# A change to a kernel

A Trainium2 kernel in raw Bass. Each change is traced through the code before it is run; then its result is given, and at the end why.

## The inputs

The reference program's inputs, by name, type and shape:

~~~text
x: float32 [32, 64, 256]
cond_1024: float32 [32, 256]
mask_BxS_ik0: int32 [32, 64]
L0_cond_norm_w: float32 [256]
L0_cond_scale_w: float32 [256, 256]
L0_cond_scale_b: float32 [256]
L0_cond_shift_w: float32 [256, 256]
L0_cond_shift_b: float32 [256]
L0_cond_qkv_w: float32 [768, 256]
L0_cond_proj_w: float32 [256, 256]
L0_cond_proj_b: float32 [256]
L0_cond_mlp_w1: float32 [2048, 256]
L0_cond_mlp_b1: float32 [2048]
L0_cond_mlp_w2: float32 [256, 1024]
L0_cond_mlp_b2: float32 [256]
~~~

## The kernel

This version passes the check below. Parts that the changes do not touch are left out, as marked.

~~~python
from contextlib import ExitStack
import concourse.bass as bass
from concourse import mybir
F32 = mybir.dt.float32
F32R = mybir.dt.float32r
I32 = mybir.dt.int32
ALU = mybir.AluOpType
ACT = mybir.ActivationFunctionType
AX_X = mybir.AxisListType.X
P = 128
BATCH, SEQ, C = 32, 64, 256
HEADS = 16
D = C // HEADS
F = 4 * C
TILES = 4
GTOK = TILES * P
GROUPS = BATCH * SEQ // GTOK
BT = P // SEQ
BG = TILES * BT
NT = GROUPS * TILES
CK = C // P
HC = HEADS // CK
FJ = F // P
PAIRS = HEADS // 2
ROWS = 4
R = P // ROWS
# ... lines 27 to 35 left out
W_STARTS = (0, WCH, *range(W1_AT, W_COLS, WCH))
W_ENDS = W_STARTS[1:] + (W_COLS,)
W_CHUNKS = len(W_STARTS)
W_LO_DVE = (7,)
SCALE_B, SHIFT_B, NORM_W, MLP_B1 = 0, CK, 2 * CK, 3 * CK
VEC_COLS = 3 * CK + 2 * FJ
def block_kernel(nc, x, cond_t, mask, weights, proj_w, mod_w, vecs, rows, out):
    x_v = x.rearrange("(g t p) c -> g p t c", g=GROUPS, t=TILES)
    out_v = out.rearrange("(n p) c -> n p c", p=P)
    with ExitStack() as ctx:
        def sb(name, shape, dt=F32):
            return ctx.enter_context(nc.sbuf_tensor(name, shape, dt))
# ... lines 48 to 55 left out
        vec = sb("vec", [P, VEC_COLS])
        proj_b = sb("proj_b", [P, C])
        mlp_b2 = sb("mlp_b2", [P, C])
        ident = sb("ident", [P, P])
# ... lines 60 to 63 left out
        row_pair = sb("row_pair", [P, BT * CK])
# ... lines 65 to 70 stand in the diff
        mask_is = sb("mask_is", [P, SEQ])
# ... lines 72 to 76 left out
        x_in = sb("x_in", [P, TILES, C])
        x_nrm = sb("x_nrm", [P, TILES, C])
# ... lines 79 to 81 left out
        x_inv = sb("x_inv", [P, TILES])
# ... lines 83 to 89 left out
        h1_hi = sb("h1_hi", [P, CK, GTOK], F32R)
        h1_lo = sb("h1_lo", [P, CK, GTOK], F32R)
# ... lines 92 to 95 left out
        s_max = sb("s_max", [P, 2, HEADS])
        m_hl = sb("m_hl", [P, ROWS, R], F32R)
        m_t = sb("m_t", [P, P], F32R)
        s_sb = sb("s_sb", [P, 2, HEADS * SEQ])
        mask_add = sb("mask_add", [P, NT, SEQ])
        v_diag = sb("v_diag", [P, TILES, PAIRS, BT, 2, D])
# ... lines 102 to 108 left out
        g_lo = sb("g_lo", [P, FJ, GTOK], F32R)
        gate_tanh = w_raw[:, :, 0:GTOK]
# ... lines 111 to 117 stand in the diff
        ps_a = ps("ps_a", [P, ROWS, 512])
        ps_c = ps("ps_c", [P, 2, 512])
        ps_m = ps("ps_m", [P, 2, 512])
# ... lines 121 to 125 left out
        first_o = ps_c[:, :, 0:P].rearrange("p b (c q) -> p b c q", c=CK)
        first_sum = ps_c[:, :, P:2 * P].rearrange("p b (c q) -> p b c q", c=CK)
# ... lines 128 to 134 stand in the diff
        mask_loaded, mod_loaded = sem("mask_loaded"), sem("mod_loaded")
# ... lines 136 to 139 left out
        consts_built, mask_step, mod_step = sem("consts_built"), sem("mask_step"), sem("mod_step")
        exp_tab_done, exp_tab_ready = sem("exp_tab_done"), sem("exp_tab_ready")
        cond_silu, mod_done, heads_ready = sem("cond_silu"), sem("mod_done"), sem("heads_ready")
        zeroed = sem("zeroed")
        half_b1_ready, cond_tanh_done = sem("half_b1_ready"), sem("cond_tanh_done")
        x_loaded, x_squared, x_powed = sem("x_loaded"), sem("x_squared"), sem("x_powed")
        x_inverted, x_normed, x_biased = sem("x_inverted"), sem("x_normed"), sem("x_biased")
        xt_done, h1_scaled, h1_full = sem("xt_done"), sem("h1_scaled"), sem("h1_full")
        h1_hi_done, h1_lo_done = sem("h1_hi_done"), sem("h1_lo_done")
        k_done, k_copied, q_done, q_copied = sem("k_done"), sem("k_copied"), sem("q_done"), sem("q_copied")
        first_s_done, first_max_done = sem("first_s_done"), sem("first_max_done")
        max_hi, max_split = sem("max_hi"), sem("max_split")
        maxt_done, maxt_copied = sem("maxt_done"), sem("maxt_copied")
        st_done, first_exp_done = sem("st_done"), sem("first_exp_done")
        mask_tab_done, mask_tab_copied = sem("mask_tab_done"), sem("mask_tab_copied")
        s_done, s_masked, max_done = sem("s_done"), sem("s_masked"), sem("max_done")
        max_subtracted, exp_done = sem("max_subtracted"), sem("exp_done")
        pt_done, pt_first, pt_second = sem("pt_done"), sem("pt_first"), sem("pt_second")
        vdiag_zeroed, vdiag_built, sum_done = sem("vdiag_zeroed"), sem("vdiag_built"), sem("sum_done")
        v_done, v_copied = sem("v_done"), sem("v_copied")
        pv_done = sem("pv_done")
# ... lines 161 to 171 left out
        ps_m_read = sem("ps_m_read")
# ... lines 173 to 175 left out
        def wait_w_lo(eng, s):
            if s in W_LO_DVE:
                eng.wait_ge(w_lo_dve, W_LO_DVE.index(s) + 1)
            else:
                eng.wait_ge(w_lo_pool, s + 1 - sum(v <= s for v in W_LO_DVE))
        last_banks = [ps_a[:, 2, 0:C], ps_a[:, 3, 0:C], ps_c[:, 0, 0:C], ps_c[:, 1, 0:C]]
        def v_bank(g, t):
            return (ps_m if is0(g) else ps_c)[:, t // 2, (t % 2) * C:(t % 2 + 1) * C]
# ... lines 184 to 231 left out
        def _(pe):
# ... lines 233 to 239 left out
            def keep_warm(n, bank=ps_c):
                for _ in range(n):
                    pe.matmul(bank[:, 1, 3 * P:4 * P], ident[:], ident[:], start=True, stop=True)
            def modulation():
                pe.wait_ge(cond_silu, 1)
                pe.wait_ge(mod_loaded, 16)
                for s in range(2):
# ... lines 247 to 251 left out
                    last.then_inc(mod_done, 1)
            def exp_table():
                pe.wait_ge(mask_step, 5)
                for b in range(BT):
                    rows_ = slice(b * SEQ, (b + 1) * SEQ)
                    mine = ident[0:BATCH, 0:BATCH].rearrange("s (n b) -> s b n", b=BT)[:, b, :]
                    pe.matmul(ps_c[rows_, 0, 0:NT], mask_bias[0:BATCH, :], mine, start=True, stop=True)
# ... lines 259 to 276 stand in the diff
                for t in range(TILES):
                    pe.wait_ge(x_normed, TILES * g + t + 1)
                    for c in range(CK):
                        last = pe.transpose(bank[:, c, t * P:(t + 1) * P], x_nrm[:, t, c * P:(c + 1) * P], ident[:])
                        if t == TILES - 1:
                            last.then_inc(xt_done, 1)
            def k_proj(g, chunks=range(CK)):
                pe.wait_ge(h1_lo_done, CK * g + CK)
                if g == 1:
                    pe.wait_ge(h1_scaled, 2 * CK)
# ... lines 287 to 297 stand in the diff
                    if is0(g):
                        pe.wait_ge(ps_m_read, 1)
                    else:
                        pe.wait_ge(h2_scaled, CK * g)
                    product(v_bank(g, t), h1, wv, slice(t * P, (t + 1) * P), slice(0, C), CK).then_inc(v_done, 1)
            def first_scores(n):
                if n == 0:
# ... lines 305 to 311 stand in the diff
                        s = r * R + BT * n + b
                        pe.matmul(ps_a[:, r, b * P:(b + 1) * P], ident_r[row_tile(r), s:s + 1].broadcast_to([R, P]),
                                  mask_row[row_tile(r), :].unsqueeze(1).broadcast_to([R, CK, SEQ]),
                                  start=(b == 0), stop=False)
                for c in range(CK):
                    for b in range(BT):
                        for r in range(ROWS):
                            at = slice(t * P + b * SEQ, t * P + (b + 1) * SEQ)
                            last = pe.matmul(ps_a[:, r, b * P + c * SEQ:b * P + (c + 1) * SEQ],
                                             by_head[row_tile(r), c, BT * t + b].rearrange("p h q -> p (h q)"),
                                             plain[row_tile(r), c, at], start=False,
                                             stop=(c == CK - 1 and b == BT - 1))
# ... lines 324 to 332 stand in the diff
                                  sel[row_tile(r), c].rearrange("p b k -> p (b k)"), m_t[row_tile(r), :],
                                  start=(c == 0), stop=False)
                for c in range(CK):
                    for b in range(BT):
                        for r in range(ROWS):
                            at = slice(t * P + b * SEQ, t * P + (b + 1) * SEQ)
# ... lines 339 to 369 left out
            def scores(g, t):
# ... lines 371 to 374 left out
                if a > 0:
                    pe.wait_ge(s_masked, a)
                for c in range(CK):
                    for b in range(BT):
                        for r in range(ROWS):
                            at = slice(t * P + b * SEQ, t * P + (b + 1) * SEQ)
# ... lines 381 to 384 left out
                last.then_inc(s_done, 1)
# ... lines 386 to 392 stand in the diff
                for half in range(2):
                    for r in (2 * half, 2 * half + 1):
                        for c in range(CK):
                            at = (2 * r + c) * P
                            last = pe.transpose(ps_spt[:, 4 * r + 2 * c:4 * r + 2 * c + 2, 1, :], s_sb[:, t % 2, at:at + P], ident[:])
                    last.then_inc(pt_done, 1)
            def p_times_v(g, t):
                n = TILES * g + t
                a = n - TILES
# ... lines 402 to 408 stand in the diff
                        last = pe.matmul(ps_sum[row_tile(r), c, :], head_ones[:].rearrange("p h d -> p (h d)"),
                                         p_t[:, r // 2, 2 * (r % 2) + c, :], start=True, stop=True)
# ... lines 411 to 413 left out
                for c in range(CK):
                    for b in range(BT):
                        at = slice(b * SEQ, (b + 1) * SEQ)
# ... lines 417 to 421 left out
            def projection(g, t):
                n = TILES * g + t
                pe.wait_ge(o_done, n + 1)
                if is0(n):
                    pe.wait_ge(pr_loaded, 16)
                for k in range(CK):
                    last = pe.matmul(ps_proj, o_t[:, k, :], w_pr[:, k, :], start=(k == 0), stop=(k == CK - 1))
                last.then_inc(proj_done, 1)
            def x1_transposed(g):
                pe.wait_ge(x1_normed, TILES * g + TILES)
                pe.wait_ge(x1_done, TILES * g + TILES)
                for c in range(CK):
                    for t in range(TILES):
                        last = pe.transpose(ps_c[:, c, t * P:(t + 1) * P], x1_nrm[:, t, c * P:(c + 1) * P], ident[:])
                    last.then_inc(x1t_done, 1)
            def mlp_gate(m, j, bank=ps_m, ahead=0):
# ... lines 438 to 443 stand in the diff
                    pe.wait_ge(gate_read, n - ahead)
                product(bank[:, 0, :], w1, h2, slice(j * P, (j + 1) * P), slice(0, GTOK), CK).then_inc(gate_done, 1)
            def mlp_up(m, j, bank=ps_m, ahead=0):
                n = FJ * m + j
                if j > ahead:
                    pe.wait_ge(up_read, n - ahead)
                product(bank[:, 1, :], w1, h2, slice(F + j * P, F + (j + 1) * P), slice(0, GTOK), CK)\
                    .then_inc(up_done, 1)
# ... lines 452 to 484 left out
                                last.then_inc(down_done, 1)
# ... lines 486 to 535 stand in the diff
                    mlp_down(m, 1)
# ... lines 537 to 551 left out
            pe.wait_ge(ident_ready, 2)
# ... lines 553 to 559 stand in the diff
            wait_w_lo(pe, 1)
            v_proj(0, range(TILES))
# ... lines 562 to 569 stand in the diff
            last = GROUPS - 1
# ... lines 571 to 574 left out
        def _(act):
# ... lines 576 to 581 left out
            def w_split_hi(s):
                act.wait_ge(w_loaded[s % 2], 16 * (s // 2 + 1))
                at, end = W_STARTS[s], W_ENDS[s]
                act.activation(w_hi[:, at:end], w_raw[:, s % 2, 0:end - at], ACT.Copy).then_inc(w_hi_done, 1)
# ... lines 586 to 593 left out
            def x_norms(g, tiles=range(TILES)):
                act.wait_ge(x_inverted, g + 1)
                act.wait_ge(x_squared, TILES * g + TILES)
                for t in tiles:
                    act.activation(x_nrm[:, t, :], x_in[:, t, :], ACT.Copy, scale=x_inv[:, t:t + 1])\
                        .then_inc(x_normed, 1)
            def h1_parts(g):
                if not is0(g):
                    act.wait_ge(v_done, TILES * g)
# ... lines 603 to 612 stand in the diff
                for c in range(CK):
                    act.wait_ge(k_done, c + 1)
                    act.activation(plain[:, c, :], k_bank(0, c), ACT.Copy).then_inc(k_copied, 1)
# ... lines 616 to 622 left out
            def first_v_copy():
                act.wait_ge(zeroed, 2)
                for t in range(TILES):
                    act.wait_ge(v_done, t // 2 * 2 + 2)
                    act.activation(v_m[:, t, :, 0:4:3, :], v_bank(0, t).rearrange("p (j h d) -> p j h d", j=PAIRS, h=2),
# ... lines 628 to 634 stand in the diff
                    act.wait_ge(exp_tab_ready, 1)
                elif n >= 2:
# ... lines 637 to 669 stand in the diff
            def p_first(g, t):
                n = TILES * g + t
                act.wait_ge(pv_done, n)
                act.wait_ge(pt_done, 2 * (n - TILES) + 1)
                act.activation(p_t[:, 0].rearrange("p j (h q) -> p (j h) q", q=SEQ), ps_spt[:, 0:8, 1, :], ACT.Copy)\
                    .then_inc(pt_first, 1)
            def x1_squares(g, t):
                n = TILES * g + t
                act.wait_ge(x1_done, n + 1)
                if not is0(g):
                    act.wait_ge(x1t_done, CK * g)
                act.activation(x1_nrm[:, t, :], x1[:, t, :], ACT.Square, scale=1.0 / 16.0,
                               accum_out=x1_ssq[:, t:t + 1]).then_inc(x1_squared, 1)
            def x1_norm(g, t):
                act.wait_ge(x1_inverted, TILES * g + t + 1)
                act.wait_ge(x1_squared, TILES * g + t + 1)
                act.activation(x1_nrm[:, t, :], x1[:, t, :], ACT.Copy, scale=x1_inv[:, t:t + 1])\
                    .then_inc(x1_normed, 1)
# ... lines 688 to 693 stand in the diff
                act.activation(gate[:, j % 2, :], bank[:, 0, :], ACT.Identity, bias=half_b1[:, j:j + 1], scale=0.5)\
                    .then_inc(gate_read, 1)
            def g_first(m, j):
                n = FJ * m + j
# ... lines 698 to 705 stand in the diff
                    if t > 0:
                        x1_squares(g, t - 1)
# ... lines 708 to 753 stand in the diff
                x1_squares(g, TILES - 1)
                x1_norm(g, TILES - 1)
                if more:
                    k_copy(g + 1)
# ... lines 758 to 775 stand in the diff
            for g in range(1, GROUPS - 1):
# ... lines 777 to 787 left out
        def _(pool):
# ... lines 789 to 804 left out
            def subtract_max(g, t):
                pool.wait_ge(max_done, TILES * (g - 1) + t + 1)
                s_v = s_sb[:, t % 2, :].rearrange("p (h k) -> p h k", h=HEADS)
                pool.tensor_tensor(s_v, s_v, s_max[:, t % 2, :].unsqueeze(2).broadcast_to([P, HEADS, SEQ]),
                                   ALU.subtract).then_inc(max_subtracted, 1)
# ... lines 810 to 821 left out
            def g_second(m, j):
                pool.wait_ge(g_hi_done, FJ * m + j + 1)
                pool.tensor_tensor(g_lo[:, j, :], gate[:, j % 2, :], g_hi[:, j, :].bitcast(F32), ALU.subtract)\
                    .then_inc((g_lo_even, g_lo_odd)[j % 2], 1)
            def w_split_lo(s):
                pool.wait_ge(w_hi_done, s + 1)
                cols = slice(W_STARTS[s], W_ENDS[s])
                raw = w_raw[:, s % 2, 0:W_ENDS[s] - W_STARTS[s]]
                pool.tensor_tensor(w_lo[:, cols], raw, w_hi[:, cols].bitcast(F32), ALU.subtract)\
                    .then_inc(w_lo_pool, 1)
# ... lines 832 to 841 left out
            def v_cleared(t):
                pool.wait_ge(pv_done, t + 1)
# ... lines 844 to 863 stand in the diff
                    x_bias(g + 1)
# ... lines 865 to 875 stand in the diff
# ... lines 876 to 882 left out
        def _(dve):
# ... lines 884 to 921 left out
            def w_split_lo(s):
                dve.wait_ge(w_hi_done, s + 1)
                cols = slice(W_STARTS[s], W_ENDS[s])
                raw = w_raw[:, s % 2, 0:W_ENDS[s] - W_STARTS[s]]
                dve.tensor_tensor(w_lo[:, cols], raw, w_hi[:, cols].bitcast(F32), ALU.subtract)\
                    .then_inc(w_lo_dve, 1)
            def cond_silu_():
                dve.wait_ge(cond_tanh_done, 1)
                dve.scalar_tensor_tensor(out=cond[:], in0=cond_tanh[:], scalar=1.0, in1=cond[:], op0=ALU.add,
                                         op1=ALU.mult).then_inc(mod_step, 1)
# ... lines 932 to 967 stand in the diff
            def adaln1(g, bank=ps_a):
                if isinstance(g, int) and g < 2:
                    pass
# ... lines 971 to 978 stand in the diff
                adaln(g, ps_c, x1t_done, h2_scaled, h2_full)
# ... lines 980 to 992 stand in the diff
                dve.wait_ge(pv_done, n + 1)
# ... lines 994 to 1000 left out
            def scores_masked(g, t):
                n = TILES * g + t
                a = n - TILES
                if a < 2:
                    dve.wait_ge(pv_done, 3 + a)
                    dve.wait_ge(mask_tab_copied, 2)
                else:
                    dve.wait_ge(pt_done, 2 * a - 2)
                dve.wait_ge(s_done, a + 1)
                dve.scalar_tensor_tensor(out=heads(s_sb[:, t % 2, :]), in0=ps_spt[:, :, 0, :],
                                         scalar=exp_tab[:, 1, n:n + 1],
                                         in1=mask_add[:, n, :].unsqueeze(1).broadcast_to([P, HEADS, SEQ]),
                                         op0=ALU.mult, op1=ALU.add).then_inc(s_masked, 1)
            def scores_max(g, t):
                a = TILES * (g - 1) + t
                dve.wait_ge(s_masked, a + 1)
                dve.tensor_reduce(s_max[:, t % 2, :], heads(s_sb[:, t % 2, :]), AX_X, ALU.max).then_inc(max_done, 1)
            def p_second(g, t):
                n = TILES * g + t
                dve.wait_ge(pv_done, n)
                dve.wait_ge(pt_done, 2 * (n - TILES) + 2)
                dve.tensor_copy(p_t[:, 1].rearrange("p j (h q) -> p (j h) q", q=SEQ), ps_spt[:, 8:16, 1, :])\
                    .then_inc(pt_second, 1)
            def normalise_o(g, t):
                n = TILES * g + t
                inv = sum_inv[:].rearrange("p (c q) -> p c q", c=CK)
                dve.wait_ge(sum_done, n - TILES + 1)
                dve.reciprocal(inv, ps_sum).then_inc(sum_inverted, 1)
                dve.wait_ge(pv_done, n + 1)
                dve.wait_ge(sum_inverted, n + 1)
                dve.wait_ge(proj_done, n)
                dve.tensor_tensor(o_t[:], ps_o, inv, ALU.mult).then_inc(o_done, 1)
# ... lines 1033 to 1039 left out
            def x_clamp(g):
                if not is0(g):
                    dve.wait_ge(x_normed, TILES * g)
                dve.wait_ge(x_powed, g + 1)
                dve.tensor_scalar(x_inv[:], x_pow[:], 1.0 / EPS, None, ALU.min).then_inc(x_inverted, 1)
# ... lines 1045 to 1058 left out
            def gated(m, j):
                n = FJ * m + j
                dve.wait_ge(up_read, n + 1)
                dve.scalar_tensor_tensor(out=gate[:, j % 2, :], in0=gate_tanh[:, j % 2, :], scalar=1.0,
                                         in1=gate[:, j % 2, :], op0=ALU.add, op1=ALU.mult).then_inc(g_done, 1)
            def g_second(m, j):
                dve.wait_ge(g_hi_done, FJ * m + j + 1)
                dve.tensor_tensor(g_lo[:, j, :], gate[:, j % 2, :], g_hi[:, j, :].bitcast(F32), ALU.subtract)\
                    .then_inc((g_lo_even, g_lo_odd)[j % 2], 1)
            def y_add(m, t, bank=None):
                n = TILES * m + t
                dve.wait_ge(down_done, n + 1)
# ... lines 1071 to 1077 stand in the diff
                        x1_add(g, t - 1)
                    if 0 < t < TILES - 1:
# ... lines 1080 to 1121 stand in the diff
                if more:
# ... lines 1123 to 1137 left out
                if more:
                    scores_masked(g + 1, 1)
# ... lines 1140 to 1146 stand in the diff
            masks()
            dve.tensor_scalar(half_b1[:], vec[:, MLP_B1:MLP_B1 + FJ], 0.5, None, ALU.mult).then_inc(half_b1_ready, 1)
# ... lines 1149 to 1193 left out
~~~

## The check

Each version is built for the chip and then run in the instruction-level simulator with its race detector on. The run must end, and the outputs must be finite and agree with the reference within bounds. A version can fail by a data race, a semaphore race, a deadlock, NaN or inf, wrong values, a read of memory that it has not written, or a refusal by the build. The simulator fills memory that was never written with NaN and refuses most reads of bytes that still belong to an earlier tile.

## Change 1, to the kernel above

~~~diff
--- before.py
+++ after.py
@@ -65,6 +65,7 @@
         sel = sb("sel", [P, CK, BT, SEQ], F32R)
         neg_half = sb("neg_half", [P, TILES])
         cond = sb("cond", [P, CK, BATCH])
+        scale_b1 = sb("scale_b1", [P, CK])
         scale_w = sb("scale_w", [P, CK, BATCH])
         shift = sb("shift", [P, CK, BATCH])
         mask_raw = sb("mask_raw", [P, SEQ], I32)
@@ -111,7 +112,7 @@
         p_t = w_raw[:, :, GTOK:2 * GTOK].rearrange("p f (j q) -> p f j q", q=P)
         first_p = s_sb[:].rearrange("p i (r c h q) -> p i r c h q", r=ROWS, c=CK, h=2)
         v_m = v_diag[:].rearrange("p t j b h d -> p t j (b h) d")
-        first_max = s_max[:, 0, :].rearrange("p (r j) -> p r j", r=ROWS)
+        first_max = s_max[:].rearrange("p i (r j) -> p i r j", r=ROWS)
         cond_tanh = y[:, 0, 0:CK * BATCH].rearrange("p (k b) -> p k b", k=CK)
         table_warm = y[:, 1, 0:1]
         mod_sb = s_sb[:, 1, :].rearrange("p (s k n) -> p s k n", s=2, k=CK)
@@ -128,7 +129,7 @@
         ps_o = ps_c[:, 0, 0:CK * P].rearrange("p (c q) -> p c q", c=CK)
         ps_sum = ps_c[:, 1, 0:CK * P].rearrange("p (c q) -> p c q", c=CK)
         ps_proj = ps_c[:, 0, 2 * P:2 * P + C]
-        ps_max = ps_a[:, 0, 2 * P:3 * P]
+        max_at = lambda n: ps_c[:, 1, 2 * P:3 * P] if n < 2 else ps_m[:, 0, 0:P]
         ps_spt = ps_a[:].rearrange("p r (a w k) -> p (r a) w k", a=4, w=2)
         PARTS = ((0, 0), (0, 1), (1, 0))
         vec_loaded, rows_loaded, cond_loaded = sem("vec_loaded"), sem("rows_loaded"), sem("cond_loaded")
@@ -259,18 +260,18 @@
                     last = pe.matmul(ps_c[rows_, 0, NT:2 * NT], seq_scale[0:BATCH, :].broadcast_to([BATCH, SEQ]), mine,
                                      start=True, stop=True)
                 last.then_inc(exp_tab_done, 1)
-            def mask_table():
+            def mask_table(i):
                 pe.wait_ge(v_copied, TILES)
-                for n in range(NT):
+                for k in range(NT // 2):
                     for b in range(BT):
-                        at = n % (NT // 2) * SEQ
-                        last = pe.matmul(ps_m[b * SEQ:(b + 1) * SEQ, n // (NT // 2), at:at + SEQ],
-                                         ident[0:BATCH, BT * n + b:BT * n + b + 1].broadcast_to([BATCH, SEQ]),
+                        seq = BT * (i * (NT // 2) + k) + b
+                        last = pe.matmul(ps_m[b * SEQ:(b + 1) * SEQ, i, k * SEQ:(k + 1) * SEQ],
+                                         ident[0:BATCH, seq:seq + 1].broadcast_to([BATCH, SEQ]),
                                          mask_bias[0:BATCH, :], start=True, stop=True)
                 last.then_inc(mask_tab_done, 1)
             def x_transposed(g, bank=ps_a):
                 if bank is ps_m:
-                    pe.wait_ge(mask_tab_copied, 2)
+                    pe.wait_ge(maxt_copied, TILES)
                 elif not is0(g):
                     pe.wait_ge(pt_first, TILES * (g - 1))
                     pe.wait_ge(pt_second, TILES * (g - 1))
@@ -287,11 +288,11 @@
                 for c in chunks:
                     product(k_bank(g, c), wqk, h1, slice(C + c * P, C + (c + 1) * P), slice(0, GTOK), CK)\
                         .then_inc(k_done, 1)
-            def q_proj(g):
+            def q_proj(g, chunks=range(CK)):
                 pe.wait_ge(h1_scaled, CK * g + CK)
                 if g == 1:
                     pe.wait_ge(first_exp_done, TILES)
-                for c in range(CK):
+                for c in chunks:
                     product(ps_a[:, c, :], wqk, h1, slice(c * P, (c + 1) * P), slice(0, GTOK), CK).then_inc(q_done, 1)
             def v_proj(g, tiles):
                 for t in tiles:
@@ -305,7 +306,9 @@
                     pe.wait_ge(q_copied, q_count(0))
                     pe.wait_ge(k_copied, k_count(0))
                 else:
-                    pe.wait_ge(first_exp_done, n)
+                    pe.wait_ge(first_max_done, n)
+                if n > 1:
+                    pe.wait_ge(first_exp_done, n - 1)
                 t = n
                 for b in range(BT):
                     for r in range(ROWS):
@@ -324,9 +327,14 @@
                 last.then_inc(first_s_done, 1)
             def max_transposed(n):
                 pe.wait_ge(max_split, n + 1)
-                pe.transpose(ps_max, m_hl[:].bitcast(F32).rearrange("p r i -> p (r i)"), ident[:]).then_inc(maxt_done, 1)
+                if n == 2:
+                    pe.wait_ge(mask_tab_copied, 2)
+                pe.transpose(max_at(n), m_hl[:].bitcast(F32).rearrange("p r i -> p (r i)"), ident[:]).then_inc(maxt_done, 1)
             def scores_t(t):
                 pe.wait_ge(maxt_copied, t + 1)
+                pe.wait_ge(first_max_done, min(t + 2, TILES))
+                if t == TILES - 1:
+                    pe.wait_ge(first_exp_done, t)
                 for c in range(CK):
                     for r in range(ROWS):
                         pe.matmul(ps_a[:, r, 2 * P + c * P:2 * P + (c + 1) * P],
@@ -386,7 +394,6 @@
             def p_transposed(g, t):
                 a = TILES * (g - 1) + t
                 pe.wait_ge(exp_done, a + 1)
-                pe.wait_ge(s_masked, a - t + min(t + 2, TILES))
                 if a > 0:
                     pe.wait_ge(pt_first, a)
                     pe.wait_ge(pt_second, a)
@@ -402,7 +409,7 @@
                 if t > 0:
                     pe.wait_ge(sum_inverted, n)
                 else:
-                    pe.wait_ge(vdiag_built, 4 * TILES * g)
+                    pe.wait_ge(vdiag_built, 2 * TILES * g)
                 for r in range(ROWS):
                     pe.wait_ge((pt_first, pt_second)[r // 2], a + 1)
                     for c in range(CK):
@@ -438,6 +445,8 @@
                 n = FJ * m + j
                 if j == 0:
                     pe.wait_ge(h2_lo_done, CK * m + CK)
+                    if m == 0:
+                        wait_w_lo(pe, W_CHUNKS - 3)
                 if j <= ahead and bank is ps_m:
                     pe.wait_ge(ps_m_read, TILES * m + 1)
                 elif j > ahead:
@@ -486,50 +495,67 @@
             def early(more):
                 return 2 if more else 6
             def stage_x(g, m, more):
+                lead = g == 1
                 for t in range(TILES):
+                    a, b = 2 * t + lead, 2 * t + 1 + lead
                     if t < TILES - 1:
-                        mlp_gate(m, 2 * t)
+                        mlp_gate(m, a)
                     p_transposed(g, t)
-                    mlp_up(m, 2 * t)
-                    mlp_gate(m, 2 * t + 1)
+                    mlp_up(m, a)
+                    if b < FJ:
+                        mlp_gate(m, b)
                     p_times_v(g, t)
-                    mlp_up(m, 2 * t + 1)
+                    if b < FJ:
+                        mlp_up(m, b)
                     if t + 2 < TILES:
                         scores(g, t + 2)
                     if t == 2:
-                        mlp_gate(m, 6)
+                        mlp_gate(m, b + 1)
                     if more and t == 3:
                         x_transposed(g + 1)
                     if t == 3:
+                        if m == 0:
+                            wait_w_lo(pe, W_CHUNKS - 2)
+                            wait_w_lo(pe, W_CHUNKS - 1)
                         mlp_down(m, 0, range(early(more)))
                     projection(g, t)
             def first_group():
                 first_scores(0)
                 exp_table()
-                mask_table()
-                for t in range(TILES):
-                    max_transposed(t)
-                    scores_t(t)
-                    if t == 0:
-                        keep_warm(4)
-                    else:
-                        projection(0, t - 1)
-                    if t == 3:
-                        k_proj(1)
-                    if t + 1 < TILES:
-                        first_scores(t + 1)
-                    first_p_times_v(t)
-                    if t == 0:
-                        pe.wait_ge(mask_tab_copied, 2)
-                        keep_warm(4, ps_m)
-                    if t == 1:
-                        x_transposed(1, ps_m)
-                q_proj(1)
-                projection(0, TILES - 1)
+                keep_warm(3)
+                first_scores(1)
+                max_transposed(0)
+                mask_table(0)
+                scores_t(0)
+                keep_warm(4)
+                first_scores(2)
+                max_transposed(1)
+                mask_table(1)
+                scores_t(1)
+                first_p_times_v(0)
+                first_scores(3)
+                max_transposed(2)
+                projection(0, 0)
+                scores_t(2)
+                max_transposed(3)
+                first_p_times_v(1)
+                x_transposed(1, ps_m)
+                scores_t(3)
+                projection(0, 1)
+                first_p_times_v(2)
+                projection(0, 2)
+                first_p_times_v(3)
+                k_proj(1, (0,))
+                projection(0, 3)
+                k_proj(1, (1,))
+                q_proj(1, (0,))
+                x1_transposed(0)
+                q_proj(1, (1,))
                 scores(1, 0)
-                x1_transposed(0)
+                v_proj(1, range(TILES))
+                mlp_gate(0, 0)
                 scores(1, 1)
-                v_proj(1, range(TILES))
+                mlp_up(0, 0)
             def stage_y(g, m, more):
                 if more:
                     mlp_down(m, 0, range(early(more), FJ))
@@ -553,7 +579,7 @@
             keep_warm(10)
             modulation()
             x_transposed(0)
-            keep_warm(28)
+            keep_warm(16)
             wait_w_lo(pe, 0)
             k_proj(0)
             q_proj(0)
@@ -562,8 +588,6 @@
             pe.wait_ge(consts_built, 4)
             pe.wait_ge(mask_step, 3)
             first_group()
-            wait_w_lo(pe, W_CHUNKS - 2)
-            wait_w_lo(pe, W_CHUNKS - 1)
             for g in range(1, GROUPS - 1):
                 stage_x(g, g - 1, True)
                 stage_y(g, g - 1, True)
@@ -603,10 +627,10 @@
                 for c in range(CK):
                     act.wait_ge(h1_full, CK * g + c + 1)
                     act.activation(h1_hi[:, c, :], h_full[:, c, :], ACT.Copy).then_inc(h1_hi_done, 1)
-            def h2_parts(g):
+            def h2_parts(g, chunks=range(CK)):
                 if not is0(g):
                     act.wait_ge(up_done, FJ * g)
-                for c in range(CK):
+                for c in chunks:
                     act.wait_ge(h2_full, CK * g + c + 1)
                     act.activation(h2_hi[:, c, :], h_full[:, c, :], ACT.Copy).then_inc(h2_hi_done, 1)
             def first_k_copy():
@@ -628,7 +652,7 @@
                                    ACT.Copy).then_inc(v_copied, 1)
             def max_copy(n):
                 act.wait_ge(maxt_done, n + 1)
-                act.activation(m_t[:], ps_max, ACT.Copy).then_inc(maxt_copied, 1)
+                act.activation(m_t[:], max_at(n), ACT.Copy).then_inc(maxt_copied, 1)
             def first_exps(n):
                 act.wait_ge(st_done, n + 1)
                 if n == 0:
@@ -637,33 +661,31 @@
                     act.wait_ge(pv_done, n - 1)
                 act.activation(first_p[:, n % 2].rearrange("p r c h q -> p r (c h q)"), ps_a[:, :, 2 * P:4 * P], ACT.Exp,
                                bias=exp_tab[:, 0, n:n + 1], scale=exp_tab[:, 1, n:n + 1]).then_inc(first_exp_done, 1)
-            def mask_copy():
-                act.wait_ge(mask_tab_done, 1)
-                for i in range(2):
-                    act.activation(mask_add[:, i * (NT // 2):(i + 1) * (NT // 2), :],
-                                   ps_m[:, i, :].rearrange("p (n k) -> p n k", k=SEQ), ACT.Copy)\
-                        .then_inc(mask_tab_copied, 1)
-            def k_copy(g):
-                for c in range(CK):
+            def mask_copy(i):
+                act.wait_ge(mask_tab_done, i + 1)
+                act.activation(mask_add[:, i * (NT // 2):(i + 1) * (NT // 2), :],
+                               ps_m[:, i, :].rearrange("p (n k) -> p n k", k=SEQ), ACT.Copy).then_inc(mask_tab_copied, 1)
+            def k_copy(g, chunks=range(CK)):
+                for c in chunks:
                     act.wait_ge(k_done, CK * g + c + 1)
                     for e in range(2):
                         act.activation(by_head[:, c, :, e, :], k_bank(g, c).rearrange("p (s k) -> p s k", k=SEQ), ACT.Copy,
                                        scale=head_eo[:, e:e + 1]).then_inc(k_copied, 1)
-            def q_copy(g):
-                for c in range(CK):
+            def q_copy(g, chunks=range(CK)):
+                for c in chunks:
                     act.wait_ge(q_done, CK * g + c + 1)
                     act.activation(plain[:, c, :], ps_a[:, c, :], ACT.Copy).then_inc(q_copied, 1)
-            def v_placed(g):
+            def v_placed(g, i):
                 if g == 1:
                     act.wait_ge(vdiag_zeroed, TILES)
-                for t in range(TILES):
-                    act.wait_ge(v_done, TILES * g + t // 2 * 2 + 2)
-                    act.wait_ge(pv_done, TILES * (g - 1) + t + 1)
-                    for b in range(BT):
-                        src = v_bank(g, t)[b * SEQ:(b + 1) * SEQ].rearrange("p (j h d) -> p j h d", j=PAIRS, h=2)
-                        for hp in range(2):
-                            act.activation(v_diag[hp * SEQ:(hp + 1) * SEQ, t, :, b, hp, :], src[:, :, hp, :], ACT.Copy)\
-                                .then_inc(vdiag_built, 1)
+                act.wait_ge(v_done, TILES * g + 2 * i + 2)
+                act.wait_ge(pv_done, TILES * (g - 1) + 2 * i + 2)
+                for b in range(BT):
+                    src = ps_c[b * SEQ:(b + 1) * SEQ, i, :].rearrange("p (t j h d) -> p (t j) h d", t=2, j=PAIRS, h=2)
+                    dst = v_diag[:, 2 * i:2 * i + 2].rearrange("p t j b h d -> p (t j) b h d")
+                    for hp in range(2):
+                        act.activation(dst[hp * SEQ:(hp + 1) * SEQ, :, b, hp, :], src[:, :, hp, :], ACT.Copy)\
+                            .then_inc(vdiag_built, 1)
             def exps(g, t):
                 act.wait_ge(max_subtracted, TILES * (g - 1) + t + 1)
                 act.activation(s_sb[:, t % 2, :], s_sb[:, t % 2, :], ACT.Exp).then_inc(exp_done, 1)
@@ -688,6 +710,8 @@
             def gate_parts(m, j, bank=ps_m):
                 n = FJ * m + j
                 act.wait_ge(gate_done, n + 1)
+                if m == 0 and j < 2:
+                    wait_w_lo(act, W_CHUNKS - 2 + j)
                 if j >= 2:
                     act.wait_ge((g_lo_even, g_lo_odd)[j % 2], FJ // 2 * m + j // 2)
                 act.activation(gate_tanh[:, j % 2, :], bank[:, 0, :], ACT.Tanh, bias=half_b1[:, j:j + 1], scale=0.5)
@@ -698,8 +722,10 @@
                 act.wait_ge(g_done, n + 1)
                 act.activation(g_hi[:, j, :], gate[:, j % 2, :], ACT.Copy).then_inc(g_hi_done, 1)
             def stage_x(g, m, more):
+                lead = g == 1
                 for t in range(TILES):
-                    gate_parts(m, 2 * t)
+                    a, b = 2 * t + lead, 2 * t + 1 + lead
+                    gate_parts(m, a)
                     p_first(g, t)
                     if t == 3:
                         x1_norm(g, 1)
@@ -708,46 +734,56 @@
                     if more and t == 3:
                         x_norms(g + 1)
                     if t + 1 < TILES:
-                        g_first(m, 2 * t)
-                        gate_parts(m, 2 * t + 1)
+                        g_first(m, a)
+                        gate_parts(m, b)
                         exps(g, t + 1)
                     else:
-                        gate_parts(m, 2 * t + 1)
-                        g_first(m, 2 * t)
+                        if b < FJ:
+                            gate_parts(m, b)
+                        g_first(m, a)
                     if t == 1 or t == 3:
                         x1_norm(g, t - 1)
                     if more and t == 1:
                         x_squares(g + 1)
-                    g_first(m, 2 * t + 1)
+                    if b < FJ:
+                        g_first(m, b)
             def first_group():
                 max_copy(0)
                 first_exps(0)
-                mask_copy()
+                mask_copy(0)
+                max_copy(1)
+                x_norms(1, (0, 1))
+                mask_copy(1)
+                first_exps(1)
+                x_norms(1, (2, 3))
+                max_copy(2)
                 w_split_hi(4)
-                max_copy(1)
-                first_exps(1)
-                x_norms(1)
-                max_copy(2)
                 first_exps(2)
+                max_copy(3)
                 x1_squares(0, 0)
                 w_split_hi(5)
-                max_copy(3)
+                first_exps(3)
                 x1_norm(0, 0)
+                x1_squares(0, 1)
                 h1_parts(1)
-                x1_squares(0, 1)
-                first_exps(3)
+                x1_norm(0, 1)
                 w_split_hi(6)
-                x1_norm(0, 1)
                 x1_squares(0, 2)
-                k_copy(1)
                 x1_norm(0, 2)
+                k_copy(1, (0,))
                 w_split_hi(7)
-                q_copy(1)
                 x1_squares(0, 3)
                 x1_norm(0, 3)
-                h2_parts(0)
-                v_placed(1)
+                k_copy(1, (1,))
+                q_copy(1, (0,))
+                h2_parts(0, (0,))
+                q_copy(1, (1,))
+                h2_parts(0, (1,))
+                v_placed(1, 0)
+                v_placed(1, 1)
+                gate_parts(0, 0)
                 exps(1, 0)
+                g_first(0, 0)
             def stage_y(g, more):
                 if more:
                     h1_parts(g + 1)
@@ -758,18 +794,18 @@
                 h2_parts(g)
                 if more:
                     q_copy(g + 1)
-                    v_placed(g + 1)
+                    v_placed(g + 1, 0)
+                    v_placed(g + 1, 1)
                     exps(g + 1, 0)
             x_squares(0)
-            x_norms(0)
             w_split_hi(0)
             w_split_hi(1)
             h1_parts(0)
             w_split_hi(2)
             first_k_copy()
             first_q_copy()
+            w_split_hi(3)
             first_v_copy()
-            w_split_hi(3)
             x_squares(1)
             first_group()
             act.wait_ge(half_b1_ready, 1)
@@ -844,20 +880,22 @@
                 pool.memset(v_diag[:, t], 0.0).then_inc(vdiag_zeroed, 1)
             def first_group():
                 x_power(1)
-                w_split_lo(3)
+                pool.wait_ge(max_split, 3)
                 w_split_lo(4)
                 v_cleared(0)
+                pool.wait_ge(max_split, 4)
+                w_split_lo(5)
                 x1_power(0, 0)
-                w_split_lo(5)
                 v_cleared(1)
                 x1_power(0, 1)
+                v_cleared(2)
+                pool.wait_ge(h1_lo_done, 2 * CK)
                 w_split_lo(6)
-                v_cleared(2)
                 x1_power(0, 2)
                 v_cleared(3)
                 x1_power(0, 3)
+                subtract_max(1, 0)
                 x_bias(1)
-                subtract_max(1, 0)
             def stage_y(g, more):
                 x1_power(g, TILES - 1)
                 if more:
@@ -865,11 +903,14 @@
                     subtract_max(g + 1, 0)
             pool.wait_ge(consts_ready, 1)
             x_power(0)
+            pool.wait_ge(x_normed, TILES)
             w_split_lo(0)
+            pool.wait_ge(h1_lo_done, CK)
             w_split_lo(1)
+            w_split_lo(2)
             pool.wait_ge(rows_loaded, 16)
             x_bias(0)
-            w_split_lo(2)
+            w_split_lo(3)
             first_group()
             for g in range(1, GROUPS - 1):
                 stage_x(g, g - 1, True)
@@ -932,36 +973,46 @@
                 dve.wait_ge(mod_step, 1)
                 dve.tensor_scalar(cond[:], cond[:], 0.5, None, ALU.mult).then_inc(cond_silu, 1)
             def modulation():
-                dve.wait_ge(vec_loaded, 16)
+                dve.wait_ge(mod_step, 2)
+                dve.wait_ge(mod_done, 1)
+                for m in range(CK):
+                    dve.tensor_scalar(scale_w[:, m, :], ps_m[:, 0, m * BATCH:(m + 1) * BATCH], scale_b1[:, m:m + 1], 0.1,
+                                      ALU.add, ALU.max).then_inc(mod_step, 1)
+                dve.wait_ge(mod_step, CK + 2)
+                for m in range(CK):
+                    dve.tensor_scalar(scale_w[:, m, :], scale_w[:, m, :], 10.0, vec[:, NORM_W + m:NORM_W + m + 1],
+                                      ALU.min, ALU.mult).then_inc(mod_step, 1)
                 dve.wait_ge(mod_done, 2)
                 for m in range(CK):
-                    cols = slice(m * BATCH, (m + 1) * BATCH)
-                    dve.tensor_scalar(scale_w[:, m, :], ps_m[:, 0, cols], vec[:, SCALE_B + m:SCALE_B + m + 1], 1.0,
-                                      ALU.add, ALU.add).then_inc(mod_step, 1)
-                    dve.tensor_scalar(shift[:, m, :], ps_m[:, 1, cols], vec[:, SHIFT_B + m:SHIFT_B + m + 1], None,
-                                      ALU.add).then_inc(mod_step, 1)
-                dve.wait_ge(mod_step, 2 * CK + 1)
-                dve.tensor_scalar(scale_w[:], scale_w[:], 0.1, 10.0, ALU.max, ALU.min).then_inc(mod_step, 1)
-                dve.wait_ge(mod_step, 2 * CK + 2)
-                for m in range(CK):
-                    dve.tensor_scalar(scale_w[:, m, :], scale_w[:, m, :], vec[:, NORM_W + m:NORM_W + m + 1], None,
-                                      ALU.mult).then_inc(ps_m_read if m == 0 else mod_step, 1)
+                    last = dve.tensor_scalar(shift[:, m, :], ps_m[:, 1, m * BATCH:(m + 1) * BATCH],
+                                             vec[:, SHIFT_B + m:SHIFT_B + m + 1], None, ALU.add)
+                    last.then_inc(ps_m_read if m == CK - 1 else mod_step, 1)
                 dve.wait_ge(ps_m_read, 1)
                 dve.wait_ge(mod_step, 3 * CK + 1)
+            def x_norms_first():
+                dve.wait_ge(x_inverted, 1)
+                dve.wait_ge(x_squared, TILES)
+                for t in range(TILES):
+                    dve.tensor_scalar(x_nrm[:, t, :], x_in[:, t, :], x_inv[:, t:t + 1], None, ALU.mult)\
+                        .then_inc(x_normed, 1)
             def by_seq(table, g, c):
                 return table[:, c, bass.ds(BG * g, BG)].unsqueeze(2).broadcast_to([P, BG, SEQ])
-            def adaln(g, src, src_done, scaled, full):
-                seqs = lambda ap: ap.rearrange("p (b k) -> p b k", b=BG)
+            seqs = lambda ap: ap.rearrange("p (b k) -> p b k", b=BG)
+            def adaln_scaled(g, src, src_done, scaled):
                 for c in range(CK):
                     dve.wait_ge(src_done, CK * g + c + 1)
                     dve.tensor_tensor(seqs(h_full[:, c, :]), seqs(src[:, c, :]), by_seq(scale_w, g, c), ALU.mult)\
                         .then_inc(scaled, 1)
+            def adaln_shifted(g, scaled, full):
                 for c in range(CK):
                     dve.wait_ge(scaled, CK * g + c + 1)
                     dve.tensor_tensor(seqs(h_full[:, c, :]), seqs(h_full[:, c, :]), by_seq(shift, g, c), ALU.add)\
                         .then_inc(full, 1)
-            def adaln_second(g, hi, hi_done, lo, lo_done):
-                for c in range(CK):
+            def adaln(g, src, src_done, scaled, full):
+                adaln_scaled(g, src, src_done, scaled)
+                adaln_shifted(g, scaled, full)
+            def adaln_second(g, hi, hi_done, lo, lo_done, chunks=range(CK)):
+                for c in chunks:
                     dve.wait_ge(hi_done, CK * g + c + 1)
                     dve.tensor_tensor(lo[:, c, :], h_full[:, c, :], hi[:, c, :].bitcast(F32), ALU.subtract)\
                         .then_inc(lo_done, 1)
@@ -971,8 +1022,8 @@
                 else:
                     dve.wait_ge(h2_lo_done, CK * (g - 1))
                 adaln(g, bank, xt_done, h1_scaled, h1_full)
-            def h1_second(g):
-                adaln_second(g, h1_hi, h1_hi_done, h1_lo, h1_lo_done)
+            def h1_second(g, chunks=range(CK)):
+                adaln_second(g, h1_hi, h1_hi_done, h1_lo, h1_lo_done, chunks)
             def adaln2(g, more):
                 if more:
                     dve.wait_ge(h1_lo_done, CK * (g + 2))
@@ -980,13 +1031,18 @@
             def h2_second(g):
                 adaln_second(g, h2_hi, h2_hi_done, h2_lo, h2_lo_done)
             def first_scores_max(n):
+                top = first_max[:, n % 2]
                 dve.wait_ge(first_s_done, n + 1)
-                dve.tensor_reduce(first_max, ps_a[:, :, 0:2 * P].rearrange("p r (a k) -> p r a k", k=SEQ), AX_X, ALU.max)\
+                if n > 1:
+                    dve.wait_ge(max_split, n - 1)
+                dve.tensor_reduce(top, ps_a[:, :, 0:2 * P].rearrange("p r (a k) -> p r a k", k=SEQ), AX_X, ALU.max)\
                     .then_inc(first_max_done, 1)
                 dve.wait_ge(first_max_done, n + 1)
-                dve.tensor_copy(m_hl[:, :, 0:BT * CK], first_max).then_inc(max_hi, 1)
+                if n > 0:
+                    dve.wait_ge(maxt_done, n)
+                dve.tensor_copy(m_hl[:, :, 0:BT * CK], top).then_inc(max_hi, 1)
                 dve.wait_ge(max_hi, n + 1)
-                dve.tensor_tensor(m_hl[:, :, BT * CK:2 * BT * CK], first_max, m_hl[:, :, 0:BT * CK].bitcast(F32),
+                dve.tensor_tensor(m_hl[:, :, BT * CK:2 * BT * CK], top, m_hl[:, :, 0:BT * CK].bitcast(F32),
                                   ALU.subtract).then_inc(max_split, 1)
             def first_normalise_o(n):
                 inv = sum_inv[:].rearrange("p (b c q) -> p b c q", b=BT, c=CK)
@@ -1071,7 +1127,9 @@
                 dve.wait_ge(y_biased, n + 1)
                 dve.tensor_tensor(y[:, t, :], ps_m[:, t % 2, 0:C] if bank is None else bank, y[:, t, :], ALU.add).then_inc(ps_m_read, 1)
             def stage_x(g, m, more):
+                lead = g == 1
                 for t in range(TILES):
+                    a, b = 2 * t + lead, 2 * t + 1 + lead
                     if 0 < t < TILES - 1:
                         scores_masked(g, t + 1)
                     if t > 0:
@@ -1080,42 +1138,50 @@
                         scores_max(g, t + 1)
                     if more and t == 2:
                         x_clamp(g + 1)
+                    if lead:
+                        g_second(m, 2 * t)
                     p_second(g, t)
-                    gate_up(m, 2 * t)
-                    gated(m, 2 * t)
+                    gate_up(m, a)
+                    gated(m, a)
                     normalise_o(g, t)
                     if t > 0:
                         x1_clamp(g, t - 1)
-                    gate_up(m, 2 * t + 1)
-                    gated(m, 2 * t + 1)
-                    g_second(m, 2 * t)
+                    if b < FJ:
+                        gate_up(m, b)
+                        gated(m, b)
+                    if not lead:
+                        g_second(m, 2 * t)
             def first_group():
                 first_scores_max(0)
                 exp_table()
                 first_scores_max(1)
+                x_clamp(1)
+                first_scores_max(2)
                 first_normalise_o(0)
-                x_clamp(1)
+                first_scores_max(3)
                 x1_add(0, 0)
-                first_scores_max(2)
                 first_normalise_o(1)
                 x1_clamp(0, 0)
+                adaln_scaled(1, ps_m, xt_done, h1_scaled)
                 x1_add(0, 1)
-                first_scores_max(3)
-                adaln1(1, ps_m)
+                adaln_shifted(1, h1_scaled, h1_full)
                 first_normalise_o(2)
-                h1_second(1)
                 x1_clamp(0, 1)
+                h1_second(1, (0,))
                 x1_add(0, 2)
+                h1_second(1, (1,))
                 x1_clamp(0, 2)
                 first_normalise_o(3)
                 x1_add(0, 3)
+                w_split_lo(7)
                 x1_clamp(0, 3)
-                w_split_lo(7)
+                adaln2(0, True)
+                h2_second(0)
                 scores_masked(1, 0)
                 scores_max(1, 0)
-                adaln2(0, True)
-                h2_second(0)
                 scores_masked(1, 1)
+                gate_up(0, 0)
+                gated(0, 0)
                 scores_max(1, 1)
             def stage_y(g, m, more):
                 x1_add(g, TILES - 1)
@@ -1140,7 +1206,10 @@
                     scores_max(g + 1, 1)
             heads_and_rows()
             cond_silu_()
+            dve.wait_ge(vec_loaded, 16)
+            dve.tensor_scalar(scale_b1[:], vec[:, SCALE_B:SCALE_B + CK], 1.0, None, ALU.add).then_inc(mod_step, 1)
             x_clamp(0)
+            x_norms_first()
             modulation()
             adaln1(0)
             h1_second(0)
~~~

### Trace

1. The diff in order.
   - `scale_b1` [P,2] is new. `first_max` takes both `s_max` halves.
   - `max_at(n)` replaces `ps_max`: ps_c bank 1 for n<2, else ps_m bank 0.
   - `mask_table(i)` is split. `x_transposed` into ps_m waits `maxt_copied`. `q_proj` takes chunks.
   - `first_scores`, `max_transposed` and `scores_t` get new waits. `p_transposed` loses its `s_masked` wait.
   - `p_times_v` waits 2·TILES·g. The w_lo waits move into `mlp_gate`, `stage_x` and `gate_parts`.
   - PE, ACT, Pool and DVE first groups are reordered. `stage_x` gets `lead`.
   - The first x_norms moves to DVE, `modulation` is rewritten, `v_placed` is merged, and Pool gets pacing waits.

2. `modulation` counts. `cond_silu_` gives mod_step 1, `scale_b1` gives 2, two max ops give 4 (wait CK+2=4), two min/mult ops give 6, and shift m=0 gives 7. Shift m=1 gives ps_m_read 1. The last wait, 3·CK+1=7, is met. The arithmetic (ps+b+1, max 0.1, min 10, times norm) is the same. `mod_done` 1 covers bank 0 while PE writes bank 1. `scale_b1` is written before the wait for 2.

3. `x_norms_first`. Can ACT and DVE increments of `x_normed` mix? ACT's `x_norms(1)` waits x_inverted 2, from `x_clamp(1)`, which itself waits x_normed 4. Counts 1 to 4 belong to DVE alone. The wait x_squared 4 orders ACT's squares before these writes.

4. First-group PSUM. `first_scores(1)` waits first_max_done 1. `scores_t(0)` waits first_max_done 2, so DVE has left ps_a. `first_scores(2)` waits first_exp_done 1 and `first_scores(3)` waits 2; `scores_t(3)` waits 3. ACT reads of columns 2P:4P are thus kept apart from PE writes to 0:2P of the same bank. `max_transposed(0)` writes ps_c bank 1; `scores_t(0)` waits maxt_copied 1 before `keep_warm(4)` touches that bank. n=2 waits mask_tab_copied 2. `x_transposed(1, ps_m)` waits maxt_copied 4, and `k_proj(1)` waits h1_scaled 4.

5. `m_t` and `m_hl`. `max_transposed(1)` follows `scores_t(0)` on PE, so maxt_done 2 proves `m_t` was read; n=2 and n=3 go the same way. DVE waits maxt_done n before rewriting `m_hl`. The `first_max` slot for n=2 waits max_split 1.

6. Deadlock over weights. Chunk 4 needs lo(2), 5 needs lo(3), 6 needs lo(4), 7 needs lo(5). Pool lo(5) waits max_split 4, from `first_scores_max(3)`, which precedes `x1_add(0,0)` on DVE. Pool lo(6) waits h1_lo_done 4; ACT reaches `h1_parts(1)` after `x1_norm(0,0)`, whose power op precedes lo(6). ACT `x1_norm(0,1)` needs `x1_power(0,1)`, also before lo(6). DVE lo(7) waits for ACT hi(7), after `k_copy(1,(0,))`, whose PE product needs only h1_lo_done 4 and earlier work. No cycle appears.

7. `gate_parts(0,0)` reads `half_b1` before ACT's wait on half_b1_ready. Is it ordered? gate_done 1 follows h2_lo_done 2, a DVE increment after the `half_b1` instruction. The Trainium skill's PSUM page states that VectorE queues are strict FIFO and engine-attached updates fire on completion; that closes it. `gate_tanh` slot 0 waits w_lo 6 and slot 1 waits w_lo 7, which are the chunks in those slots.

8. `lead` loop. For g=1 the a values are 1,3,5,7 and b are 2,4,6,8; b=8 is skipped. PE emits gate 7 as b+1 at t=2. ACT `gate_parts(0,2)` waits g_lo_even 1, from DVE `g_second(0,0)` at t=0, which needs g_hi_done 1 from the end of the ACT first group. At t=3, g_second(6) follows `g_first(6)` of t=2. For later groups b+1 is 6 at t=2, as it was.

9. `v_placed`: 2 calls × 2 b × 2 hp = 8 increments per group, matching 2·TILES·g. Waits v_done 4g+2, 4g+4 and pv_done for both tiles of a bank hold.

10. `p_transposed`. The line `pe.wait_ge(s_masked, a - t + min(t + 2, TILES))` is gone. `ps_spt = ps_a[:]...(a w k)` interleaves scores (w=0) and transposes (w=1) in every one of the four banks. `scores_masked(g, t+1)` on DVE reads w=0 of all banks; `p_transposed(g, t)` on PE writes w=1 of all banks. Bytes are disjoint, banks and quadrants are not. Does another line order the two?

11. First case, g=1, t=0. PE does `scores(1,1)`, `mlp_up(0,0)`, `mlp_gate(0,1)` (gate_read ≥1), then transposes after exp_done 1. That exp needs max_subtracted 1, hence max_done 1, from `scores_max(1,0)`, which DVE issues before `scores_masked(1,1)`. gate_read 1 comes from ACT after gate_done 1. Neither says s_masked reached 2; the old value was 0+2.

12. Middle case, g=2, t=1, a=5. PE: `scores(2,3)` belongs to the end of t=1; `scores(2,2)` ends t=0. Then `mlp_gate(1,2)` waits gate_read 10, and the transposes wait exp_done 6, pt_first 5 and pt_second 5. `exps(2,1)` follows `scores_max(2,1)`. DVE's `scores_masked(2,2)` comes at the head of t=1, after `p_second(2,0)`, `gated(1,1)` and `g_second(1,0)`. None of the PE waits is met by an instruction after that read. The read's own wait, pt_done 2·6−2=10, covers transposes 0 to 4, not number 5. So the pair is unordered in both directions.

13. Timing. After `mlp_up(1,1)` PE has only the scores and one gate product. DVE has the gate read, gated and g_second passes of 512 columns, then a 1024-element masked read. Overlap is plausible. t=2 has the same shape; t=3 has no later scores in the group.

14. The Trainium skill's PSUM page says TensorE writing while VectorE reads the same bank and quadrant raises a collision, disjoint columns included, and asks for guards by bank. The rest of the kernel does guard so, as step 4 shows.

15. Forecast: counts, values and progress hold elsewhere. The fault expected first is the unordered transpose write against the masked-scores read in ps_a banks 0 to 3, from `p_transposed(1, 0)` onward. The remaining doubt is whether the detector treats same-bank, disjoint-byte accesses as a conflict without an actual overlap in time.

Verdict before the run: it fails with a data race (chance of passing: 36 in 100).

### Result

The version failed with a data race.

~~~text
PsumBankConflict: PSUM bank conflict (core 0): PE WRITE(ps_a) and the earlier DVE READ(ps_a) both use PSUM bank 0, partitions 0-31, and nothing orders them: the earlier instruction is DVE instruction #86 and engine PE is only synchronized with DVE instructions through #85.
Prior Instruction I-3510 : DVE TensorScalarPtr wait:S[s_done]>=2 out=[dt.float32@s_sb_set+1024:[[2048, 128], [1, 1024]]] in=[dt.float32@ps_a_set:[[2048, 128], [128, 16], [1, 64]], dt.float32@exp_tab_set+21:[[32, 128], [1, 1]], dt.float32@mask_add_set+320:[[1024, 128], [0, 16], [1, 64]]] op0=AluOpType.mult reverse0=False op1=AluOpType.add reverse1=False apply_transpose=False is_tensor_scalar_addr=False is_scalar_tensor_tensor=True is_tensor_tensor_scan=False negate_second_output=False  update:S[s_masked]++1
Current Instruction I-847 :  PE Matmult wait:S[exp_done]>=1 out=[dt.float32@ps_a_set+64:[[2048, 128], [128, 2], [1, 64]]] in=[dt.float32@ident_set:[[128, 128], [1, 128]], dt.float32@s_sb_set:[[2048, 128], [1, 128]]] start_tensor_calc=True stop_tensor_calc=True is_transpose=True tile_size=(128, 128) tile_position=(0, 0) 
~~~

## Trying a fix

Steps 10, 11 and 15 found this fault: DVE #86, I-3510, is `scores_masked(1, 1)` (`s_done` 2), and I-847 is the first transpose of `p_transposed(1, 0)`. The deleted `s_masked` wait must return, since `exp_done` 1 proves DVE only through #85.

~~~diff
--- before.py
+++ after.py
@@ -395,4 +395,5 @@
                 a = TILES * (g - 1) + t
                 pe.wait_ge(exp_done, a + 1)
+                pe.wait_ge(s_masked, a - t + min(t + 2, TILES))
                 if a > 0:
                     pe.wait_ge(pt_first, a)
~~~

For g=1 the counts are 2, 3, 4, 4, so each transpose follows the masked read of the next tile; ACT's `p_first`, behind `pt_done`, follows it too. `scores(g, t + 2)` is issued one step before the wait needing it, and DVE reaches the read through earlier gate work, so no cycle appears. The remaining risk is a later conflict or wrong count in the reordered groups, hidden until now. Chance of passing: 80 in 100.

The patched version passed the check.

The check passes, and the line cures the fault: DVE's masked read now comes before PE's transposes. The patched version was not run on a chip. "each transpose follows the masked read of the next tile" is false at t=3, which has no next tile; count 4 there is tile 3's own read. One deletion of the change is given up, and with it the overlap of that read with the transposes.

## Why change 1 failed

The rule is in the message (one bank, same partitions, nothing ordering the two) and on the Trainium skill's PSUM page, which asks for guards by bank × quadrant, not by bytes. Before the change the deleted wait alone held the transpose of the message behind that read.

A run on the chip can go wrong too: the page reports PSUM_COLLISION, status 1004 and mostly wrong reads, disjoint columns included, when the two overlap in time.

The trace in hindsight. The forecast of a failure was right. Step 10 found the removed wait and the shared banks; step 11 decided it, with the exact pair of the message and the old value 2.

Steps 10 and 11 hold. Recounted: mod_step 7, 8 `vdiag_built` per group, gate_read 10 and pt_done 10 for a=6 all agree with the code.

Step 12 is wrong that `scores(2,2)` ends t=0, and step 13 that PE has only the scores and one gate product there: `stage_x` issues `projection(2, 0)` between `scores(2, 2)` and `mlp_gate(1, 2)`. Its wait, `o_done` 9, is met by `normalise_o(2, 0)`, which DVE issues before the masked read, so step 12's finding of no order stands.

Step 6 rests partly on the left-out weight loads. Step 7 rests on the left-out value of `W_CHUNKS` and on the left-out DVE calls after `half_b1`.

The failing result settles the doubt of step 15: disjoint bytes in one bank count, and missing order is enough. That run stopped at the first pair, so it does not show the g=2 case of steps 12 and 13; the patched version passed with the wait in every group.

To carry over. When a change drops or moves a wait before a PSUM access, list every access, read or write, that another engine makes to the same bank and quadrant, disjoint columns included, and check that the remaining waits order each pair one way or the other. A chain that starts at the instruction just before the other engine's access does not order the pair.
